# A change to a kernel

A Trainium2 kernel in raw Bass. Each change is traced through the code before it is run; then its result is given, and at the end why.

## The inputs

From the reference program:

~~~python
kernel_name = 'mk_decoder_preln_d1_seqx_r8_83f4bb'
~~~

The reference program's inputs, by name, type and shape:

~~~text
x: float32 [64, 64, 128]
ctx_768: float32 [64, 64, 96]
L0_attn_key: float32 [4, 256, 128]
L0_attn_value: float32 [4, 256, 128]
L0_attn_in_proj_weight: float32 [384, 128]
L0_attn_out_proj_weight: float32 [128, 128]
L0_xattn_Wq: float32 [128, 128]
L0_xattn_bq: float32 [128]
L0_xattn_Wk: float32 [96, 128]
L0_xattn_bk: float32 [128]
L0_xattn_Wv: float32 [96, 128]
L0_xattn_bv: float32 [128]
L0_xattn_W1: float32 [128, 256]
L0_xattn_b1: float32 [256]
L0_xattn_W2: float32 [256, 128]
L0_xattn_b2: float32 [128]
L0_ffn_wq: float32 [128, 128]
L0_ffn_wk: float32 [128, 128]
L0_ffn_wv: float32 [128, 128]
L0_ffn_wo: float32 [128, 128]
L0_ffn_w_router: float32 [128, 8]
L0_ffn_wg: float32 [8, 128, 384]
L0_ffn_wu: float32 [8, 128, 384]
L0_ffn_wd: float32 [8, 384, 128]
L0_ffn_g1: float32 [128]
L0_ffn_g2: float32 [128]
~~~

## The kernel

This version passes the check below. Parts that the changes do not touch are left out, as marked.

~~~python
from contextlib import ExitStack
import numpy as np
import concourse.bass as bass
from concourse import mybir
F32 = mybir.dt.float32
BF16 = mybir.dt.bfloat16
I32 = mybir.dt.int32
U32 = mybir.dt.uint32
ALU = mybir.AluOpType
ACT = mybir.ActivationFunctionType
AX = mybir.AxisListType
P = 128
BATCH, SEQ, E, CE = 64, 64, 128, 96
HEADS, D = 16, 8
TOKENS = BATCH * SEQ
TILE, SUB = 512, 4
TILES = TOKENS // TILE
SUBS = TOKENS // P
EXPERTS, HIDDEN = 8, 384
# ... lines 20 to 23 left out
VW = HEADS * (D + 1)
PAD = 48
JOBS = 6
ITERS = TILES // 2
C_ID, C_ROT, C_LOW, C_COS, C_SIN, C_MASK, C_IOTA, C_BLK = 0, 128, 256, 384, 448, 512, 576, 584
C_ALL = C_BLK + BLOCKS
N_LOADS = 23
EXPORT = 3 * 16
def constants():
    c = np.zeros((P, C_ALL), np.float32)
    c[:, C_ID:C_ID + P] = np.eye(P)
    half = D // 2
    for o in range(P):
        d = o % D
        if d < half:
            c[o + half, C_ROT + o] = -1.0
        else:
            c[o - half, C_ROT + o] = 1.0
    c[:, C_LOW:C_LOW + P] = np.triu(np.ones((P, P)), 1)
    inv = 1.0 / 10000.0 ** (np.arange(0, D, 2, dtype=np.float32) / D)
    freqs = np.einsum("i,j->ij", np.arange(SEQ, dtype=np.float32), inv)
    emb = np.concatenate([freqs, freqs], axis=-1)
    c[:, C_COS:C_COS + SEQ] = np.tile(np.cos(emb).T, (HEADS, 1))
    c[:, C_SIN:C_SIN + SEQ] = np.tile(np.sin(emb).T, (HEADS, 1))
    q, k = np.arange(P)[:, None] % SEQ, np.arange(SEQ)[None, :]
    c[:, C_MASK:C_MASK + SEQ] = np.where(k > q, -1e30, 0.0)
# ... lines 50 to 71 stand in the diff
    return (j % JOBS) // 2
def wait(eng, sem, value):
    if not (isinstance(value, int) and value <= 0):
        eng.wait_ge(sem, value)
def build(nc, a, out):
    with ExitStack() as ctx:
        _build(nc, ctx, a, out)
def _build(nc, ctx, a, out):
    def sb(name, shape, dt=F32):
        return ctx.enter_context(nc.sbuf_tensor(name, shape, dt))
    def sem(name):
        return ctx.enter_context(nc.semaphore(name))
# ... lines 84 to 101 left out
    xin = [sb(f"xin{r}", [P, SUB, E]) for r in range(2)]
    cin = [sb(f"cin{r}", [P, SUB, CE]) for r in range(2)]
    xres = [sb(f"xres{r}", [P, SUB, E]) for r in range(2)]
    fres = [sb(f"fres{r}", [P, SUB, E]) for r in range(2)]
    xh = sb("xh", [P, SUB, E])
    hn = sb("hn", [P, SUB, E])
    hres = sb("hres", [P, SUB, E])
    base = sb("base", [P, SUB, E])
    lgs = sb("lgs", [P, SUB, EXPERTS])
    stats = sb("stats", [P, SUB, 6])
    mv = sb("mv", [P, SUB, 2])
    rstd = sb("rstd", [P, SUB])
    rboth = sb("rboth", [P, SUB])
    pt = sb("pt", [P, 4, SUB])
    xT = sb("xT", [P, TILE])
    cT = sb("cT", [CE, TILE])
    oT = sb("oT", [P, TILE])
    h1T = sb("h1T", [P, 2, TILE])
    hT = sb("hT", [P, TILE])
    rope = sb("rope", [P, 2, TILE])
    qT = [sb(f"qT{r}", [P, TILE]) for r in range(2)]
    kS = [sb(f"kS{r}", [P, TILE]) for r in range(2)]
    kbd = [sb(f"kbd{r}", [P, HEADS, TILE]) for r in range(2)]
    vbd = [sb(f"vbd{r}", [P, (2 * SUB + 1) * VW]) for r in range(2)]
    probs = [sb(f"probs{r}", [P, HEADS, SEQ]) for r in range(2)]
    probsT = [sb(f"probsT{r}", [P, HEADS // 2, P]) for r in range(2)]
    rmax = [sb(f"rmax{r}", [P, HEADS]) for r in range(2)]
    rden = sb("rden", [P, HEADS])
    att = [sb(f"att{r}", [P, SUB, E]) for r in range(2)]
    lg_all = sb("lg_all", [P, SUBS, EXPERTS])
    ones = sb("ones", [P, P])
    zrow = sb("zrow", [P, E])
    turn = sb("turn", [P, 1])
    big = EXPERTS * SUBS
    route = kbd[1][:].rearrange("p h t -> p (h t)")
    spare = kbd[0][:].rearrange("p h t -> p (h t)")
    def grid(k):
        return route[:, k * big:(k + 1) * big].rearrange("p (s e) -> p s e", e=EXPERTS)
# ... lines 140 to 152 left out
    def spare_pair(at, n):
        return [spare[:, at + r * n:at + (r + 1) * n] for r in range(2)]
# ... lines 155 to 160 left out
    hn_all = route[:, 16 * big:].rearrange("p (s e) -> p s e", e=E)
    hn_dram = nc.dram_tensor("hn_dram", [P, SUBS, E], F32).ap()
    base_dram = nc.dram_tensor("base_dram", [P, SUBS, E], F32).ap()
    xs_dram = nc.dram_tensor("xs_dram", [BLOCKS * P, E], F32).ap()
# ... lines 165 to 172 stand in the diff
    pool_const = sem("pool_const")
    const_ready = sem("const_ready")
    setup_filled = sem("setup_filled")
    setup_drained = sem("setup_drained")
    x_loaded = [sem(f"x_loaded{r}") for r in range(2)]
    ctx_loaded = [sem(f"ctx_loaded{r}") for r in range(2)]
    kbd_loaded = [sem(f"kbd_loaded{r}") for r in range(2)]
    scores_ready = sem("scores_ready")
    rmax_ready = sem("rmax_ready")
    centered = sem("centered")
# ... lines 183 to 199 stand in the diff
    sel_ready = sem("sel_ready")
    ranks_ready = sem("ranks_ready")
    gap_ready = sem("gap_ready")
    weight_ready = sem("weight_ready")
# ... lines 204 to 220 left out
    def steps_before(i, j):
        return 4 + i * sum(steps.values()) + sum(steps[x] for x in range(1, j))
    def pair_no(i, j, p):
        return i * (JOBS * SUB) + j * SUB + p
    def tile_no(i, j):
        return 2 * i + 2 * (j // JOBS) + j % 2
    def tile_turn(i, j):
        return i + j // JOBS
    def job_turn(i, j):
        return 3 * i + j // 2
    def norm_index(i, j, which):
        if which == "pre":
            return j + 1 if isinstance(i, int) and i == 0 and j <= 1 else norms_before(i, j - 1) + 1
# ... lines 234 to 244 stand in the diff
        slot(0, 0)
        with eng.Fori(0, ITERS - 1) as i:
            for j in range(1, JOBS + 1):
# ... lines 248 to 265 stand in the diff
        def step(ins):
            n[0] += 1
            ins.then_inc(dve_chain, 1)
            dve.wait_ge(dve_chain, n[0])
        iota = const[:, C_IOTA:C_IOTA + EXPERTS].unsqueeze(1).broadcast_to([P, SUBS, EXPERTS])
        def wide(x):
            return x.unsqueeze(2).broadcast_to([P, SUBS, EXPERTS])
        dve.wait_ge(exported, EXPORT * (TILES + 1))
        for src, top, idx, oh in ((lg_all[:], top0, idx0, oh0), (second, top1, idx1, oh1)):
            step(V.reduce_max(top, src, AX.X))
            step(V.tensor_tensor(less, src, wide(top), ALU.is_lt))
# ... lines 277 to 281 left out
        V.tensor_tensor(sel3, oh0, oh1, ALU.add).then_inc(sel_ready, 1)
# ... lines 283 to 287 left out
        src, dst = scan0, scan1
        for k in (1, 2, 4, 8, 16):
            V.tensor_copy(dst[:, 0:k, :], src[:, 0:k, :])
            step(V.tensor_tensor(dst[:, k:, :], src[:, k:, :], src[:, 0:SUBS - k, :], ALU.add))
            src, dst = dst, src
# ... lines 293 to 314 left out
        V.tensor_scalar(expert_of[:], past_sum, float(EXPERTS - 1), None, ALU.min).then_inc(pos_ready, 1)
# ... lines 316 to 342 left out
    def experts_sp(sp):
        sp.wait_ge(scattered, 16 * 2 * SUBS)
# ... lines 345 to 348 left out
        def load(j, r):
            sp.dma_start(xb[r], one(xs_b, j)).then_inc(xb_loaded[r], 16)
        load(0, 0)
        load(1, 1)
        def step(j, r):
            if there(j + 2):
                sp.wait_ge(xbT_filled, j + 1)
                load(j + 2, r)
            if there(j - 1):
                sp.wait_ge(y_copied, j)
                sp.dma_start(one(ys_b, j - 1), yb[1 - r]).then_inc(ys_stored[1 - r], 16)
        blocks(sp, step)
        sp.wait_ge(y_copied, BLOCKS)
        sp.dma_start(one(ys_b, BLOCKS - 1), yb[(BLOCKS - 1) % 2]).then_inc(ys_stored[(BLOCKS - 1) % 2], 16)
        sp.dma_start(hn_all, base_dram).then_inc(base_loaded, 16)
        for t in range(TILES):
            sp.wait_ge(summed, (t + 1) * SUB)
            sp.dma_start(out_t[t], hn_all[:, t * SUB:(t + 1) * SUB, :]).then_inc(stored, 16)
        sp.wait_ge(stored, 16 * TILES)
    def experts_pe(pe):
# ... lines 369 to 372 left out
        def expert(j):
            at = expert_of[0:1, j:j + 1] if isinstance(j, int) else expert_of[0:1, bass.ds(j, 1)]
            return pe.value_load(at, min_val=0, max_val=EXPERTS - 1)
        def rows_T(j, r, half):
            pe.wait_ge(xb_loaded[r], half * 16 + 16)
            wait(pe, xbT_copied, j)
            nc.tensor.transpose(x_bank, xb[r], ident).then_inc(xbT_filled, 1)
        def gate_up(j, r):
            pe.wait_ge(xbT_copied, j + 1)
            wait(pe, h_ready, j - 1)
# ... lines 383 to 387 left out
        def hidden_T(j, r):
            pe.wait_ge(h_ready, j + 1)
            wait(pe, hbT_copied, j - 1)
# ... lines 391 to 393 left out
        def down(j, r):
            pe.wait_ge(hbT_copied, j + 1)
            wait(pe, y_copied, j)
# ... lines 397 to 416 left out
    def experts_act(act):
        def rows_out(j, r):
            act.wait_ge(xbT_filled, j + 1)
            wait(act, gu_filled, j - 1)
# ... lines 421 to 423 left out
        def step(j, r):
            act.wait_ge(gu_filled, j + 1)
            wait(act, h_ready, j - 1)
# ... lines 427 to 430 left out
            wait(act, y_filled, j - 1)
            nc.scalar.activation(hbT[r], h_bank[r], ACT.Copy, scale=0.5).then_inc(hbT_copied, 1)
        blocks(act, step)
    def experts_dve(dve):
        V = nc.vector
        def copy_y(j, r, half):
            dve.wait_ge(y_filled, j + 1)
            wait(dve, ys_stored[r], half * 16)
            V.tensor_scalar(yb[r], y_bank, 1.0, None, ALU.mult).then_inc(y_copied, 1)
        def step(j, r):
            dve.wait_ge(tanh_ready, j + 1)
            V.scalar_tensor_tensor(th[r], th[r], 1.0, g_bank[r], ALU.add, ALU.mult).then_inc(gated, 1)
            wait(dve, hbT_filled, j - 1)
            dve.wait_ge(gated, j + 1)
            V.tensor_tensor(hh[r], th[r], u_bank[r], ALU.mult).then_inc(h_ready, 1)
# ... lines 446 to 460 left out
        V = nc.vector
# ... lines 462 to 481 left out
    def _(sp):
        def load_tile(t, r):
            sp.dma_start(xin[r][:], dyn(x_t, t)).then_inc(x_loaded[r], 16)
            sp.dma_start(cin[r][:], dyn(c_t, t)).then_inc(ctx_loaded[r], 16)
# ... lines 486 to 499 left out
        assert len(loads) == N_LOADS
        for dst, src in loads:
            sp.dma_start(dst, src).then_inc(weights_loaded, 16)
        load_tile(0, 0)
        load_tile(1, 1)
        gu = w_gu[:].rearrange("p (e k h) -> p e k h", e=EXPERTS, k=2)
        sp.dma_start(gu[:, :, 0, :], a["L0_ffn_wg"].rearrange("x p h -> p x h")).then_inc(gate_up_loaded, 16)
        sp.dma_start(gu[:, :, 1, :], a["L0_ffn_wu"].rearrange("x p h -> p x h")).then_inc(gate_up_loaded, 16)
        wd_v = w_d[:].rearrange("p c (x e) -> p c x e", x=EXPERTS)
        for c in range(HC):
            sp.dma_start(wd_v[:, c], a["L0_ffn_wd"][:, c * P:(c + 1) * P, :].rearrange("x p e -> p x e"))\
# ... lines 511 to 517 stand in the diff
            t = tile_no(i, j)
            wait(sp, export_ready, t + 1)
            sl = slice(t * SUB, t * SUB + SUB) if isinstance(t, int) else bass.ds(t * SUB, SUB)
            sp.dma_start(hn_dram[:, sl, :], hn[:]).then_inc(exported, 16)
            sp.dma_start(base_dram[:, sl, :], base[:]).then_inc(exported, 16)
            sp.dma_start(lg_all[:, sl, :], lgs[:]).then_inc(exported, 16)
        sp.wait_ge(pool_const, 1)
        sp.sem_inc(exported, EXPORT)
        sp.dma_start(xs_dram.rearrange("(b p) e -> p b e", p=P),
                     zrow[:].unsqueeze(1).broadcast_to([P, BLOCKS, E])).then_inc(xs_cleared, 16)
# ... lines 528 to 534 stand in the diff
            if j in (5, 6):
                export(i, j - 1)
        walk(sp, slot)
        export(ITERS - 1, JOBS - 1)
        sp.wait_ge(exported, EXPORT * (TILES + 1))
        sp.wait_ge(scores_ready, TILES * 3 * SUB)
        sp.dma_start(hn_all, hn_dram).then_inc(hn_loaded, 16)
        experts_sp(sp)
    @block.tensor
    def _(pe):
        mm = nc.tensor.matmul
        def setup():
            pe.wait_ge(weights_loaded, 16 * N_LOADS)
            for k in range(4):
                last = nc.tensor.transpose(ps_g[:, k * P:(k + 1) * P], raw[:, k, :], ident)
# ... lines 550 to 552 left out
            for k in range(2):
                last = nc.tensor.transpose(ps_g[:, k * P:(k + 1) * P], w_f[:, k, :], ident)
            last.then_inc(setup_filled, 1)
            pe.wait_ge(setup_drained, 2)
            for k in range(2):
                last = mm(ps_g[:, k * P:(k + 1) * P], rawT[:, k, :], const[:, C_ROT:C_ROT + P],
# ... lines 559 to 595 stand in the diff
                    last = mm(ps_g[:, s * P:(s + 1) * P], oT[:, s * P:(s + 1) * P], w, start=True, stop=True)
            elif name in ("h0", "h1"):
                k = int(name[1])
                last = mm(ps_g[:], w1[:, k * P:(k + 1) * P], oT[:], start=True, stop=True)
            elif name == "ff":
                for s in range(SUB):
                    for k in range(2):
                        last = mm(ps_g[:, s * P:(s + 1) * P], h1T[:, k, s * P:(s + 1) * P], w2[:, k, :],
                                  start=(k == 0), stop=(k == 1))
            elif name == "lg":
                for s in range(SUB):
                    last = mm(ps_g[:, s * EXPERTS:(s + 1) * EXPERTS], hT[:, s * P:(s + 1) * P], w_r[:],
# ... lines 608 to 626 stand in the diff
                for b in range(2):
                    rows = slice(SEQ * b, SEQ * b + SEQ)
                    o = ps_s[half][rows, 8 * g:8 * g + 8, :]
                    if causal:
                        mm(o, identb[:, rows], maskb[:].unsqueeze(1).broadcast_to([P, 8, SEQ]),
                           start=True, stop=False)
                for b in range(2):
                    rows = slice(SEQ * b, SEQ * b + SEQ)
                    o = ps_s[half][rows, 8 * g:8 * g + 8, :]
                    tok = (2 * p + b) * SEQ
                    last = mm(o, qT[r][:, tok:tok + SEQ], kbd[r][:, 8 * g:8 * g + 8, tok:tok + SEQ],
                              start=not causal, stop=True)
            last.then_inc(scores_ready, 1)
        def transpose_probs(i, j, p):
            n = pair_no(i, j, p)
            pe.wait_ge(probs_ready, n + 1)
            flat = probs[p % 2][:].rearrange("p h k -> p (h k)")
            for g in range(2):
                wait(pe, probsT_copied, 2 * n + g - 1)
                for k in range(4):
                    c = (4 * g + k) * P
                    last = nc.tensor.transpose(ps_t[g][:, k, :], flat[:, c:c + P], ident)
                last.then_inc(probsT_filled, 1)
# ... lines 650 to 684 stand in the diff
    @block.scalar
    def _(act):
        def exps(i, j, p):
            n = pair_no(i, j, p)
            act.wait_ge(centered, n + 1)
# ... lines 690 to 707 stand in the diff
                ins = nc.scalar.activation(cT[:], ps_g[0:CE, :], ACT.Copy)
            elif name == "oT" and kind == 1:
                ins = nc.scalar.activation(oT[:], ps_g[:], ACT.Identity, bias=cols[:, 2:3])
            elif name == "oT":
                ins = nc.scalar.activation(oT[:], ps_g[:], ACT.Copy)
            elif name == "hT":
                ins = nc.scalar.activation(hT[:], ps_g[:], ACT.Copy)
            elif name in ("h0", "h1"):
                k = int(name[1])
                ins = nc.scalar.activation(h1T[:, k, :], ps_g[:], ACT.Relu, bias=cols[:, 3 + k:4 + k])
            elif name == "q":
                ins = (nc.scalar.activation(qT[r][:], ps_g[:], ACT.Identity, bias=cols[:, 0:1]) if kind == 1
                       else nc.scalar.activation(qT[r][:], ps_g[:], ACT.Copy))
# ... lines 721 to 727 stand in the diff
        act.wait_ge(setup_filled, 2)
        nc.scalar.activation(rawT[:].rearrange("p a b -> p (a b)"), ps_g[:, 0:2 * P], ACT.Copy)\
          .then_inc(setup_drained, 1)
        act.wait_ge(setup_filled, 3)
# ... lines 732 to 747 stand in the diff
    @block.vector
    def _(dve):
        V = nc.vector
        def softmax_shift(i, j, p):
            n = pair_no(i, j, p)
            dve.wait_ge(scores_ready, n + 1)
            V.reduce_max(rmax[p % 2][:], ps_s[p % 2][:], AX.X).then_inc(rmax_ready, 1)
            wait(dve, probsT_filled, 2 * (n - 1))
            dve.wait_ge(rmax_ready, n + 1)
# ... lines 757 to 768 stand in the diff
            dve.wait_ge(rden_ready, n + 1)
# ... lines 770 to 777 stand in the diff
            wait_plain(stats_ready, m)
# ... lines 779 to 784 stand in the diff
                    if centre:
                        last = V.tensor_scalar(dst[:, s, :], src[:, s, :], mv[:, s, 0:1], factor[:, s:s + 1],
                                               ALU.subtract, ALU.mult)
                    else:
                        last = V.tensor_scalar(dst[:, s, :], src[:, s, :], factor[:, s:s + 1], None, ALU.mult)
            last.then_inc(normed, 1)
# ... lines 791 to 872 stand in the diff
        for k in range(2):
            V.tensor_scalar(w_f[:, k, :], rawf[:, k, :], cols[:, 5:6], None, ALU.mult)
# ... lines 875 to 906 stand in the diff
    @block.gpsimd
    def _(pool):
        G = nc.gpsimd
# ... lines 910 to 920 left out
        for r in range(2):
            v = vbd[r][:, 0:2 * SUB * VW].rearrange("p (b k c) -> p b k c", b=2 * SUB, k=HEADS // 2)
            for q in range(2):
                rows = slice(SEQ * q, SEQ * q + SEQ)
                last = G.memset(v[rows, :, :, q * (D + 1) + D:q * (D + 1) + D + 1], 1.0)
        last.then_inc(pool_const, 1)
        def chain(k0):
            count = [k0]
            def step(out_, x, y, op):
                wait(pool, pool_step, count[0])
# ... lines 931 to 954 left out
        G.tensor_scalar(w_gu[:], w_gu[:], cols[:, 6:7], None, ALU.mult).then_inc(gate_up_ready, 1)
        def slot(i, j):
# ... lines 957 to 959 left out
            if j in (1, 2):
                layer_norm(k0, m, False)
                pool.wait_ge(normed, m)
                G.tensor_tensor(xres[j - 1][:], xres[j - 1][:], b2[:].unsqueeze(1).broadcast_to([P, SUB, E]),
                                ALU.add).then_inc(b2_added, 1)
# ... lines 965 to 994 left out
~~~

## The check

Each version is built for the chip and then run in the instruction-level simulator with its race detector on. The run must end, and the outputs must be finite and agree with the reference within bounds. A version can fail by a data race, a semaphore race, a deadlock, NaN or inf, wrong values, a read of memory that it has not written, or a refusal by the build. The simulator fills memory that was never written with NaN and refuses most reads of bytes that still belong to an earlier tile. The race detector takes semaphore waits and drains, with what follows from them, as order. Queue order serves between TensorE's matmuls and transposes, except in the row-tile case below; on another engine it does not order a compute instruction's write after an earlier compute instruction's read, whatever the distance. It also counts as data races, when nothing orders them, two engines on one PSUM bank and 32-partition quadrant, reads included; two matmuls from different row tiles of one tiling mode into one bank and quadrant; and two Pool instructions in which different Q7 cores both read or both write the same 16 partitions, the cores being counted from each operand's start partition. A wait on an engine's compute instruction covers its earlier compute instructions. Most reads of SBUF or PSUM bytes last written under another tensor's name are refused, padding included.

## Change 1, to the kernel above

~~~diff
--- before.py
+++ after.py
@@ -50,22 +50,56 @@
     c[:, C_IOTA:C_IOTA + EXPERTS] = np.arange(EXPERTS)
     c[:, C_BLK:C_BLK + BLOCKS] = np.arange(BLOCKS)
     return c
-SLOT_FIRST = (("xT", "k"), ("q",), ("v0", "v1"), ())
-SLOT_A = (("oT", "wo", "cT"), ("k", "v0", "v1"), ("xT", "q"), ())
-SLOT_B = (("oT", "h0", "h1", "ff"), (), ("xT", "k", "kr"), ("q", "qr", "v0", "v1"))
-SLOT_C = (("oT", "wo"), ("xT", "k"), ("q", "v0", "v1"), ("hT", "lg"))
-SLOTS = {1: SLOT_A, 2: SLOT_A, 3: SLOT_B, 4: SLOT_B, 5: SLOT_C, 6: SLOT_C}
+SLOT_FIRST = ((("xT",), ("k",), ()), (("q",), ("v0",), ()), (("v1",), (), ()), ((), (), ()))
+SLOT_A = ((("cT",), ("oT", "k"), ("wo", "st")), (("v0", "ap"), ("xT",), ("v1",)),
+          (("q",), (), ()), ((), (), ()))
+SLOT_B = (((), ("oT",), ("h0", "h1")), (("ff", "st"), (), ("ap",)),
+          (("xT",), ("k",), ("kr",)), (("q",), ("qr",), ("v0", "v1")))
+SLOT_C = ((("st",), ("oT",), ("ap",)), (("xT", "wo"), ("k", "st2"), ("q",)),
+          (("v0", "ap2"), ("hT",), ("v1",)), (("lg",), (), ()))
+SLOTS = {0: SLOT_FIRST, 1: SLOT_A, 2: SLOT_A, 3: SLOT_B, 4: SLOT_B, 5: SLOT_C, 6: SLOT_C}
 PRE0 = ("xT", "k", "q", "v0", "v1")
-POST = {0: ("oT", "wo"), 1: ("oT", "h0", "h1", "ff"), 2: ("oT", "wo", "hT", "lg")}
-N_SLOT = {j: sum(len(c) for c in SLOTS[j]) for j in SLOTS}
-N_ITER = sum(N_SLOT.values())
-N_FIRST = len(PRE0) + sum(len(c) for c in SLOT_FIRST)
+POST = {0: ("oT", "wo"), 1: ("oT", "h0", "h1", "ff"), 2: ("oT", "wo", "st2", "ap2", "hT", "lg")}
+TAIL = ("oT", "wo", "st2", "ap2", "hT", "lg")
+ON_DVE_ONLY = ("st", "ap", "st2", "ap2")
+def ring_uses(j, last=False):
+    post = () if j == 0 else POST[((j - 1) % JOBS) // 2]
+    for p in range(SUB):
+        for place in range(3):
+            if place == 2 and p > 0:
+                yield p, place, "att"
+            for name in SLOTS[j][p][place]:
+                if name in post or not last:
+                    yield p, place, name
+    yield SUB - 1, 3, "att"
+def count(uses):
+    return sum(name not in ON_DVE_ONLY for _, _, name in uses)
+N_SLOT = {j: count(ring_uses(j)) for j in SLOTS}
+N_ITER = sum(N_SLOT[j] for j in range(1, JOBS + 1))
+N_FIRST = len(PRE0) + N_SLOT[0]
+assert N_ITER % 2 == 0
 NORMS = {1: 1, 2: 1, 3: 1, 4: 1, 5: 2, 6: 2}
 NORMS_ITER, NORMS_FIRST = sum(NORMS.values()), 2
-def glue_before(i, j):
-    if j == 0:
-        return len(PRE0)
-    return N_FIRST + i * N_ITER + sum(N_SLOT[x] for x in range(1, j))
+class Use:
+    def __init__(self, i, c):
+        self.i, self.c, self.bank = i, c, c % 2
+    def filled(self):
+        return self.i * N_ITER + (self.c + 1)
+    def before_in_bank(self):
+        return self.i * (N_ITER // 2) + self.c // 2
+    def drained(self):
+        return self.i * (N_ITER // 2) + (self.c // 2 + 1)
+def use_of(i, j, p, place, name, last=False):
+    base = len(PRE0) if j == 0 else N_FIRST + sum(N_SLOT[x] for x in range(1, j))
+    n = 0
+    for step in ring_uses(j, last):
+        if step == (p, place, name):
+            return Use(i, base + n)
+        n += step[2] not in ON_DVE_ONLY
+    raise ValueError(name)
+def named_use(i, j, name, last=False):
+    p, place, _ = next(x for x in ring_uses(j, last) if x[2] == name)
+    return use_of(i, j, p, place, name, last)
 def norms_before(i, j):
     return NORMS_FIRST + i * NORMS_ITER + sum(NORMS[x] for x in range(1, j))
 def kind_of(j):
@@ -165,8 +199,8 @@
     ys_dram = nc.dram_tensor("ys_dram", [BLOCKS * P, E], F32).ap()
     ps_s = [ctx.enter_context(nc.psum_tensor(f"ps_s{r}", [P, HEADS, SEQ], F32)) for r in range(2)]
     ps_t = [ctx.enter_context(nc.psum_tensor(f"ps_t{r}", [P, 4, P], F32)) for r in range(2)]
-    ps_o = ctx.enter_context(nc.psum_tensor("ps_o", [P, 512], F32))
-    ps_g = ctx.enter_context(nc.psum_tensor("ps_g", [P, 512], F32))
+    ring = [ctx.enter_context(nc.psum_tensor(f"ring{r}", [P, 512], F32)) for r in range(2)]
+    ps_o, ps_g = ring
     weights_loaded = sem("weights_loaded")
     gate_up_loaded = sem("gate_up_loaded")
     pool_clear = sem("pool_clear")
@@ -183,17 +217,15 @@
     probs_ready = sem("probs_ready")
     probsT_filled = sem("probsT_filled")
     probsT_copied = sem("probsT_copied")
-    out_ready = sem("out_ready")
     rden_ready = sem("rden_ready")
-    heads_ready = sem("heads_ready")
-    glue_filled = sem("glue_filled")
-    glue_drained = sem("glue_drained")
+    ring_filled = sem("ring_filled")
+    ring_drained = [sem(f"ring_drained{r}") for r in range(2)]
     stats_ready = sem("stats_ready")
     mv_ready = sem("mv_ready")
     pool_step = sem("pool_step")
     normed = sem("normed")
     b2_added = sem("b2_added")
-    roped = sem("roped")
+    rotated = sem("rotated")
     exported = sem("exported")
     export_ready = sem("export_ready")
     dve_chain = sem("dve_chain")
@@ -234,11 +266,6 @@
         if isinstance(i, int) and i == ITERS - 1:
             return norms_before(i, JOBS - 1) + (1 if j == JOBS - 2 else 2)
         return norms_before(i, j + 1) + 2
-    def key_uses(i, j):
-        if isinstance(i, int) and i == 0 and j <= 1:
-            return glue_before(0, 0) * j + 2
-        flat = sum(SLOTS[j - 1], ())
-        return glue_before(i, j - 1) + flat.index("kr" if kind_of(j) == 2 else "k") + 1
     def is_last(i, j):
         return isinstance(i, int) and i == ITERS - 1 and j == JOBS - 1
     def walk(eng, slot):
@@ -248,18 +275,35 @@
                 slot(i, j)
         for j in range(1, JOBS):
             slot(ITERS - 1, j)
-    def glue_uses(i, j, p):
-        chunks = SLOT_FIRST if j == 0 else SLOTS[j]
+    def steps_at(i, j, p, place):
         post = () if j == 0 else POST[kind_of(j - 1)]
-        if is_last(i, j):
-            chunks = [[name for name in c if name in post] for c in chunks]
-        n = glue_before(i, j) + sum(len(c) for c in chunks[:p])
-        for k, name in enumerate(chunks[p]):
-            yield n + k, name, j - 1 if name in post else j + 1
-    def tail_uses():
-        n = glue_before(ITERS - 1, JOBS - 1) + len(POST[2])
-        for k, name in enumerate(POST[2]):
-            yield n + k, name, JOBS - 1
+        last = is_last(i, j)
+        for name in SLOTS[j][p][place]:
+            if name in post:
+                yield use_of(i, j, p, place, name, last), name, j - 1
+            elif not last:
+                yield use_of(i, j, p, place, name), name, j + 1
+    def att_use(i, j, p):
+        place = (p + 1, 2) if p < SUB - 1 else (p, 3)
+        return use_of(i, j, *place, "att", is_last(i, j))
+    def source(i, j, name):
+        if name in TAIL[0:2] + ("h0", "h1", "hT", "ff", "lg"):
+            if isinstance(i, int) and i == ITERS - 1 and j == JOBS - 1:
+                return tail_use(name)
+            return named_use(i, j + 1, name, is_last(i, j + 1))
+        if isinstance(i, int) and i == 0 and j == 0:
+            return Use(0, PRE0.index(name))
+        return named_use(i, j - 1, name)
+    def att_before(i, j, p):
+        if p >= 2:
+            return att_use(i, j, p - 2)
+        if j == 1:
+            return Use(i, N_FIRST - 2 + p)
+        return att_use(i, j - 1, p + 2)
+    def tail_use(name):
+        names = [x for x in TAIL if x not in ON_DVE_ONLY]
+        c = N_FIRST + sum(N_SLOT[x] for x in range(1, JOBS - 1)) + count(ring_uses(JOBS - 1, True))
+        return Use(ITERS - 1, c + names.index(name))
     def route_dve(dve):
         V = nc.vector
         n = [0]
@@ -511,7 +555,11 @@
               .then_inc(gate_up_loaded, 16)
         def spread_keys(i, j):
             r = j % 2
-            sp.wait_ge(glue_drained, key_uses(i, j))
+            if kind_of(j) == 2:
+                sp.wait_ge(rotated, 2 * tile_no(i, j) + 1)
+            else:
+                u = source(i, j, "k")
+                sp.wait_ge(ring_drained[u.bank], u.drained())
             for h in range(HEADS):
                 sp.dma_start(kbd[r][D * h:D * h + D, h, :], kS[r][D * h:D * h + D, :]).then_inc(kbd_loaded[r], 16)
         def export(i, j):
@@ -528,7 +576,8 @@
         spread_keys(0, 0)
         def slot(i, j):
             if j in (3, 4) and not (isinstance(i, int) and i == ITERS - 1):
-                wait(sp, glue_drained, glue_before(i, j))
+                u = named_use(i, j - 2, "q")
+                sp.wait_ge(ring_drained[u.bank], u.drained())
                 load_tile(2 * i + 2 + (j - 3), j - 3)
             if not is_last(i, j):
                 spread_keys(i, j + 1)
@@ -559,37 +608,53 @@
                           start=True, stop=True)
             last.then_inc(setup_filled, 1)
             pe.wait_ge(setup_drained, 3)
-        def transposes(src, rows=P):
+        def transposes(ps_g, src, rows=P):
             for s in range(SUB):
                 last = nc.tensor.transpose(ps_g[0:rows, s * P:(s + 1) * P], src[:, s, :], ident)
             return last
-        def values(src, w, half):
+        def values(ps_g, src, w, half):
             for b in range(SUB):
                 col = (half * SUB + b) * SEQ
                 for q in range(2):
                     last = mm(ps_g[SEQ * q:SEQ * q + SEQ, b * P:(b + 1) * P], src[:, col:col + SEQ], w,
                               start=True, stop=True)
             return last
-        def use(n, name, i, j):
+        def copied(i, j, name):
+            u = source(i, j, name)
+            pe.wait_ge(ring_drained[u.bank], u.drained())
+        def use(u, name, i, j):
             kind = kind_of(j)
             r = j % 2
+            if name in ON_DVE_ONLY:
+                return
             if name == "xT":
                 pe.wait_ge(normed, norm_index(i, j, "pre"))
-            if name == "hT":
+            elif name == "hT":
                 pe.wait_ge(normed, norm_index(i, j, "post"))
-            if name == "oT":
-                pe.wait_ge(heads_ready, pair_no(i, j, SUB - 1) + 1)
-            if name == "cT":
+            elif name == "oT":
+                u3 = att_use(i, j, SUB - 1)
+                pe.wait_ge(ring_drained[u3.bank], u3.drained())
+            elif name == "cT":
                 pe.wait_ge(ctx_loaded[r], 16 * (tile_turn(i, j) + 1))
-            wait(pe, glue_drained, n)
+            elif name in ("wo", "h0", "h1"):
+                copied(i, j, "oT")
+            elif name == "ff":
+                copied(i, j, "h0")
+                copied(i, j, "h1")
+            elif name == "lg":
+                copied(i, j, "hT")
+            else:
+                copied(i, j, "cT" if kind == 1 and name != "q" else "xT")
+            wait(pe, ring_drained[u.bank], u.before_in_bank())
+            ps_g = ring[u.bank]
             if name == "xT":
-                last = transposes(xh)
+                last = transposes(ps_g, xh)
             elif name == "cT":
-                last = transposes(cin[r], CE)
+                last = transposes(ps_g, cin[r], CE)
             elif name == "oT":
-                last = transposes(att[r])
+                last = transposes(ps_g, att[r])
             elif name == "hT":
-                last = transposes(hn)
+                last = transposes(ps_g, hn)
             elif name == "wo":
                 w = w_a[:, 3, :] if kind == 0 else w_f[:, 5, :]
                 for s in range(SUB):
@@ -608,19 +673,22 @@
                               start=True, stop=True)
             elif name in ("v0", "v1"):
                 src, w = {0: (xT, w_a[:, 2, :]), 1: (cT, w_x[0:CE, 2, :]), 2: (xT, w_f[:, 2, :])}[kind]
-                last = values(src, w, int(name[1]))
+                last = values(ps_g, src, w, int(name[1]))
             else:
                 w = {(0, "q"): w_a[:, 0, :], (0, "k"): w_a[:, 1, :], (1, "q"): w_x[:, 0, :],
                      (1, "k"): w_x[0:CE, 1, :], (2, "q"): w_f[:, 0, :], (2, "k"): w_f[:, 1, :],
                      (2, "qr"): w_f[:, 3, :], (2, "kr"): w_f[:, 4, :]}[kind, name]
                 last = mm(ps_g[:], w, (cT if kind == 1 and name == "k" else xT)[:], start=True, stop=True)
-            last.then_inc(glue_filled, 1)
+            last.then_inc(ring_filled, 1)
         def scores(i, j, p):
             n = pair_no(i, j, p)
             r, half = j % 2, p % 2
             if p == 0:
                 pe.wait_ge(kbd_loaded[r], 16 * HEADS * (job_turn(i, j) + 1))
-                pe.wait_ge(glue_drained, glue_before(i, j))
+                if kind_of(j) == 2:
+                    pe.wait_ge(rotated, 2 * tile_no(i, j) + 2)
+                else:
+                    copied(i, j, "q")
             wait(pe, centered, n - 1)
             causal = kind_of(j) != 1
             for g in range(2):
@@ -650,35 +718,47 @@
         def attend(i, j, p):
             n = pair_no(i, j, p)
             r = j % 2
-            wait(pe, heads_ready, n)
+            u = att_use(i, j, p)
             pe.wait_ge(probsT_copied, 2 * n + 2)
             if p == 0:
-                pe.wait_ge(glue_drained, glue_before(i, j))
-            o = ps_o[:, 0:2 * (VW + PAD)].rearrange("p (b c) -> p b c", b=2)
+                for name in ("v0", "v1"):
+                    if j != 1:
+                        copied(i, j, name)
+            wait(pe, ring_drained[u.bank], u.before_in_bank())
+            o = ring[u.bank][:, 0:2 * (VW + PAD)].rearrange("p (b c) -> p b c", b=2)
             for k in range(HEADS // 2):
                 c = 2 * (D + 1) * k
                 v = vbd[r][:, 2 * p * VW + c:2 * p * VW + c + 2 * VW].rearrange("p (b c) -> p b c", b=2)
                 last = mm(o[:, :, c:c + PAD], probsT[p % 2][:, k, :], v[:, :, 0:PAD], start=True, stop=True)
-            last.then_inc(out_ready, 1)
+            last.then_inc(ring_filled, 1)
         setup()
         for k, name in enumerate(PRE0):
-            use(k, name, 0, 0)
+            use(Use(0, k), name, 0, 0)
         scores(0, 0, 0)
         def slot(i, j):
             for p in range(SUB):
                 if p < SUB - 1:
                     scores(i, j, p + 1)
+                for u, name, jj in steps_at(i, j, p, 0):
+                    use(u, name, i, jj)
                 transpose_probs(i, j, p)
-                for n, name, jj in glue_uses(i, j, p):
-                    use(n, name, i, jj)
-                attend(i, j, p)
+                for u, name, jj in steps_at(i, j, p, 1):
+                    use(u, name, i, jj)
+                if p > 0:
+                    attend(i, j, p - 1)
+                for u, name, jj in steps_at(i, j, p, 2):
+                    use(u, name, i, jj)
+            attend(i, j, SUB - 1)
             if not is_last(i, j):
                 scores(i, j + 1, 0)
         walk(pe, slot)
-        for n, name, j in tail_uses():
-            use(n, name, ITERS - 1, j)
+        for name in TAIL:
+            if name not in ON_DVE_ONLY:
+                use(tail_use(name), name, ITERS - 1, JOBS - 1)
         pe.wait_ge(sel_ready, 1)
-        pe.wait_ge(glue_drained, glue_before(ITERS - 1, JOBS - 1) + 2 * len(POST[2]))
+        for name in ("hT", "lg"):
+            u = tail_use(name)
+            pe.wait_ge(ring_drained[u.bank], u.drained())
         mm(ps_g[:, 0:SUBS * EXPERTS], const[:, C_LOW:C_LOW + P], sel[:], start=True, stop=True)
         mm(ps_g[:, 256:512], ones[:], sel[:], start=True, stop=True).then_inc(ranks_ready, 1)
         experts_pe(pe)
@@ -690,18 +770,20 @@
             nc.scalar.activation(probs[p % 2][:], probs[p % 2][:], ACT.Exp, scale=SCALE).then_inc(probs_ready, 1)
         def copy_probsT(i, j, p):
             n = pair_no(i, j, p)
-            wait(act, out_ready, n - 1)
+            if not (isinstance(n, int) and n < 2):
+                act.wait_ge(ring_filled, att_before(i, j, p).filled())
             for g in range(2):
                 act.wait_ge(probsT_filled, 2 * n + g + 1)
                 nc.scalar.activation(probsT[p % 2][:, 4 * g:4 * g + 4, :], ps_t[g][:], ACT.Copy)\
                   .then_inc(probsT_copied, 1)
-        def use(n, name, i, j):
+        def use(u, name, i, j):
             kind, r = kind_of(j), j % 2
-            if name in ("wo", "ff", "lg", "v0", "v1", "qr", "kr") or (kind == 2 and name in ("q", "k")):
+            if name in ("wo", "ff", "lg", "v0", "v1", "qr", "kr") + ON_DVE_ONLY or (kind == 2 and name in ("q", "k")):
                 return
             if name == "k":
                 wait(act, kbd_loaded[r], 16 * HEADS * job_turn(i, j))
-            act.wait_ge(glue_filled, n + 1)
+            act.wait_ge(ring_filled, u.filled())
+            ps_g = ring[u.bank]
             if name == "xT":
                 ins = nc.scalar.activation(xT[:], ps_g[:], ACT.Copy)
             elif name == "cT":
@@ -721,7 +803,7 @@
             elif name == "k":
                 ins = (nc.scalar.activation(kS[r][:], ps_g[:], ACT.Identity, bias=cols[:, 1:2]) if kind == 1
                        else nc.scalar.activation(kS[r][:], ps_g[:], ACT.Copy))
-            ins.then_inc(glue_drained, 1)
+            ins.then_inc(ring_drained[u.bank], 1)
         act.wait_ge(weights_loaded, 16 * N_LOADS)
         act.wait_ge(setup_filled, 1)
         nc.scalar.activation(w_a[:].rearrange("p a b -> p (a b)"), ps_g[:], ACT.Copy).then_inc(setup_drained, 1)
@@ -732,16 +814,19 @@
         nc.scalar.activation(w_f[:, 3:5, :].rearrange("p a b -> p (a b)"), ps_g[:, 0:2 * P], ACT.Copy)\
           .then_inc(setup_drained, 1)
         for k, name in enumerate(PRE0):
-            use(k, name, 0, 0)
+            use(Use(0, k), name, 0, 0)
         def slot(i, j):
             for p in range(SUB):
                 exps(i, j, p)
+                for u, name, jj in steps_at(i, j, p, 0):
+                    use(u, name, i, jj)
                 copy_probsT(i, j, p)
-                for n, name, jj in glue_uses(i, j, p):
-                    use(n, name, i, jj)
+                for place in (1, 2):
+                    for u, name, jj in steps_at(i, j, p, place):
+                        use(u, name, i, jj)
         walk(act, slot)
-        for n, name, j in tail_uses():
-            use(n, name, ITERS - 1, j)
+        for name in TAIL:
+            use(None if name in ON_DVE_ONLY else tail_use(name), name, ITERS - 1, JOBS - 1)
         act.wait_ge(gap_ready, 1)
         nc.scalar.activation(w1st[:], gap[:], ACT.Exp).then_inc(weight_ready, 1)
         experts_act(act)
@@ -757,12 +842,14 @@
             V.tensor_tensor(probs[p % 2][:], ps_s[p % 2][:],
                             rmax[p % 2][:].unsqueeze(2).broadcast_to([P, HEADS, SEQ]), ALU.subtract)\
              .then_inc(centered, 1)
-        def normalise(n, r, p):
-            dve.wait_ge(out_ready, n + 1)
+        def normalise(i, j, p):
+            n, r, u = pair_no(i, j, p), j % 2, att_use(i, j, p)
+            dve.wait_ge(ring_filled, u.filled())
             halves = []
             for b in range(2):
                 rows = slice(SEQ * b, SEQ * b + SEQ)
-                o = ps_o[rows, b * (VW + PAD):b * (VW + PAD) + VW].rearrange("p (h c) -> p h c", h=HEADS)
+                at = b * (VW + PAD)
+                o = ring[u.bank][rows, at:at + VW].rearrange("p (h c) -> p h c", h=HEADS)
                 halves.append((rows, o))
                 last = V.reciprocal(rden[rows, :], o[:, :, D])
             last.then_inc(rden_ready, 1)
@@ -770,8 +857,8 @@
             for rows, o in halves:
                 last = V.tensor_tensor(att[r][rows, p, :].rearrange("p (h d) -> p h d", h=HEADS), o[:, :, 0:D],
                                        rden[rows, :].unsqueeze(2).broadcast_to([SEQ, HEADS, D]), ALU.mult)
-            last.then_inc(heads_ready, 1)
-        def norm(m, factors_at, src, pieces):
+            last.then_inc(ring_drained[u.bank], 1)
+        def stats_of(m, src):
             for s in range(SUB):
                 last = V.bn_stats(stats[:, s, :], src[:, s, :])
             last.then_inc(stats_ready, 1)
@@ -779,6 +866,7 @@
             for s in range(SUB):
                 last = V.bn_aggr(mv[:, s, :], stats[:, s, :])
             last.then_inc(mv_ready, 1)
+        def apply(factors_at, src, pieces):
             dve.wait_ge(pool_step, factors_at)
             for dst, factor, centre in pieces:
                 for s in range(SUB):
@@ -791,82 +879,83 @@
         def wait_plain(sem_, value):
             dve.wait_ge(sem_, value)
             V.tensor_copy(turn[:], small[:, 0:1])
-        def pre_norm(i, j):
+        def pre_stats(i, j):
             kind, r = kind_of(j), j % 2
-            m = norm_index(i, j, "pre")
-            at = 2 * (j + 1) if isinstance(i, int) and i == 0 and j <= 1 else steps_before(i, j - 1)
-            if not (isinstance(i, int) and i == 0 and j <= 1):
-                at = at + (7 if kind == 2 else 2)
             if kind == 0:
                 dve.wait_ge(x_loaded[r], 16 * (tile_turn(i, j) + 1))
-                norm(m, at, xin[r], ((xh, rstd, True),))
-            elif kind == 1:
-                norm(m, at, xres[r], ((xh, rstd, True),))
             else:
-                norm(m, at, xres[r], ((fres[r], rstd, True), (xh, rboth, True)))
-        def values_out(n, i, j, half):
+                u = source(i, j - 2, "wo" if kind == 1 else "ff")
+                dve.wait_ge(ring_drained[u.bank], u.drained())
+            stats_of(norm_index(i, j, "pre"), (xin if kind == 0 else xres)[r])
+        def pre_apply(i, j):
+            kind, r = kind_of(j), j % 2
+            if isinstance(i, int) and i == 0 and j <= 1:
+                at = 2 * (j + 1)
+            else:
+                at = steps_before(i, j - 1) + (7 if kind == 2 else 2)
+            src = (xin if kind == 0 else xres)[r]
+            apply(at, src, ((fres[r], rstd, True), (xh, rboth, True)) if kind == 2 else ((xh, rstd, True),))
+        def values_out(u, i, j, half):
             r = j % 2
-            dve.wait_ge(glue_filled, n + 1)
+            dve.wait_ge(ring_filled, u.filled())
+            ps_g = ring[u.bank]
             v = vbd[r][:, 4 * half * VW:4 * (half + 1) * VW].rearrange("p (b k c) -> p b k c", b=4, k=HEADS // 2)
             ps = ps_g[:].rearrange("p (b k c) -> p b k c", b=4, k=HEADS // 2)
             for q in range(2):
                 rows = slice(SEQ * q, SEQ * q + SEQ)
                 last = V.tensor_copy(v[rows, :, :, q * (D + 1):q * (D + 1) + D], ps[rows, :, :, q * D:q * D + D])
-            last.then_inc(glue_drained, 1)
+            last.then_inc(ring_drained[u.bank], 1)
         def table(c):
             return const[:, c:c + SEQ].unsqueeze(1).broadcast_to([P, 2 * SUB, SEQ])
         def by_seq(ap):
             return ap.rearrange("p (b q) -> p b q", q=SEQ)
-        def use(n, name, i, j):
+        def use(u, name, i, j):
             kind, r = kind_of(j), j % 2
-            if name in ("v0", "v1"):
-                values_out(n, i, j, int(name[1]))
-            elif name == "wo" and kind == 0:
-                dve.wait_ge(glue_filled, n + 1)
-                V.tensor_tensor(xres[r][:], ps_g[:].rearrange("p (s e) -> p s e", s=SUB), xin[r][:], ALU.add)\
-                 .then_inc(glue_drained, 1)
-                dve.wait_ge(glue_drained, n + 1)
-                pre_norm(i, j + 2)
-            elif name == "ff":
-                dve.wait_ge(b2_added, tile_no(i, j) + 1)
-                dve.wait_ge(glue_filled, n + 1)
-                V.tensor_tensor(xres[r][:], ps_g[:].rearrange("p (s e) -> p s e", s=SUB), xres[r][:], ALU.add)\
-                 .then_inc(glue_drained, 1)
-                dve.wait_ge(glue_drained, n + 1)
-                pre_norm(i, j + 2)
-            elif name == "wo":
-                dve.wait_ge(glue_filled, n + 1)
-                V.tensor_tensor(hres[:], ps_g[:].rearrange("p (s e) -> p s e", s=SUB), fres[r][:], ALU.add)\
-                 .then_inc(glue_drained, 1)
-            elif name == "lg":
-                dve.wait_ge(glue_filled, n + 1)
-                V.tensor_copy(lgs[:].rearrange("p s e -> p (s e)"), ps_g[:, 0:SUB * EXPERTS])\
-                 .then_inc(glue_drained, 1)
-                dve.wait_ge(glue_drained, n + 1)
-                V.tensor_tensor(base[:], hres[:], xres[r][:], ALU.add).then_inc(export_ready, 1)
-            elif kind == 2 and name in ("q", "k"):
-                dve.wait_ge(glue_filled, n + 1)
-                V.tensor_tensor(by_seq(rope[:, 0, :]), by_seq(ps_g[:]), table(C_COS), ALU.mult)\
-                 .then_inc(glue_drained, 1)
-            elif name in ("qr", "kr"):
-                dve.wait_ge(glue_filled, n + 1)
-                V.tensor_tensor(by_seq(rope[:, 1, :]), by_seq(ps_g[:]), table(C_SIN), ALU.mult)\
-                 .then_inc(roped, 1)
-                dve.wait_ge(roped, 2 * tile_no(i, j) + (1 if name == "kr" else 2))
-                if name == "kr":
-                    wait(dve, kbd_loaded[r], 16 * HEADS * job_turn(i, j))
-                dst = (qT if name == "qr" else kS)[r]
-                ins = V.tensor_tensor(dst[:], rope[:, 0, :], rope[:, 1, :], ALU.add)
-                ins.then_inc(glue_drained, 1)
-        def rms_norm(i, j):
-            t = tile_no(i, j)
-            dve.wait_ge(exported, EXPORT * (t + 1))
-            m = norm_index(i, j, "post")
+            if name == "st":
+                pre_stats(i, j)
+            elif name == "ap":
+                pre_apply(i, j)
+            elif name == "st2":
+                wo = source(i, j, "wo")
+                dve.wait_ge(ring_drained[wo.bank], wo.drained())
+                stats_of(norm_index(i, j, "post"), hres)
+            elif name == "ap2":
+                dve.wait_ge(exported, EXPORT * (tile_no(i, j) + 1))
+                apply(rms_at(i, j), hres, ((hn, rstd, False),))
+            elif name in ("v0", "v1"):
+                values_out(u, i, j, int(name[1]))
+            elif name in ("wo", "ff", "lg", "qr", "kr") or (kind == 2 and name in ("q", "k")):
+                if name == "ff":
+                    dve.wait_ge(b2_added, tile_no(i, j) + 1)
+                dve.wait_ge(ring_filled, u.filled())
+                ps_g = ring[u.bank]
+                drained = ring_drained[u.bank]
+                by_sub = ps_g[:].rearrange("p (s e) -> p s e", s=SUB)
+                if name == "wo" and kind == 0:
+                    V.tensor_tensor(xres[r][:], by_sub, xin[r][:], ALU.add).then_inc(drained, 1)
+                elif name == "ff":
+                    V.tensor_tensor(xres[r][:], by_sub, xres[r][:], ALU.add).then_inc(drained, 1)
+                elif name == "wo":
+                    V.tensor_tensor(hres[:], by_sub, fres[r][:], ALU.add).then_inc(drained, 1)
+                elif name == "lg":
+                    V.tensor_copy(lgs[:].rearrange("p s e -> p (s e)"), ps_g[:, 0:SUB * EXPERTS]).then_inc(drained, 1)
+                    dve.wait_ge(drained, u.drained())
+                    V.tensor_tensor(base[:], hres[:], xres[r][:], ALU.add).then_inc(export_ready, 1)
+                elif name in ("q", "k"):
+                    V.tensor_tensor(by_seq(rope[:, 0, :]), by_seq(ps_g[:]), table(C_COS), ALU.mult)\
+                     .then_inc(drained, 1)
+                else:
+                    V.tensor_tensor(by_seq(rope[:, 1, :]), by_seq(ps_g[:]), table(C_SIN), ALU.mult)\
+                     .then_inc(drained, 1)
+                    dve.wait_ge(drained, u.drained())
+                    if name == "kr":
+                        wait(dve, kbd_loaded[r], 16 * HEADS * job_turn(i, j))
+                    dst = (qT if name == "qr" else kS)[r]
+                    V.tensor_tensor(dst[:], rope[:, 0, :], rope[:, 1, :], ALU.add).then_inc(rotated, 1)
+        def rms_at(i, j):
             if isinstance(i, int) and i == ITERS - 1:
-                at = steps_before(i, JOBS - 1) + (4 if j == JOBS - 2 else 8)
-            else:
-                at = steps_before(i, j + 1) + 6
-            norm(m, at, hres, ((hn, rstd, False),))
+                return steps_before(i, JOBS - 1) + (4 if j == JOBS - 2 else 8)
+            return steps_before(i, j + 1) + 6
         dve.wait_ge(weights_loaded, 16 * N_LOADS)
         V.tensor_copy(identb[:], ident)
         V.tensor_copy(maskb[:], const[:, C_MASK:C_MASK + SEQ])
@@ -875,32 +964,27 @@
         V.tensor_scalar(w_f[:, 2, :], w_f[:, 2, :], cols[:, 5:6], None, ALU.mult)
         V.tensor_scalar(w_r[:], w_r[:], cols[:, 6:7], None, ALU.mult).then_inc(const_ready, 1)
         dve.wait_ge(pool_const, 1)
-        pre_norm(0, 0)
+        pre_stats(0, 0)
+        pre_apply(0, 0)
         for k, name in enumerate(PRE0):
-            use(k, name, 0, 0)
-        pre_norm(0, 1)
+            use(Use(0, k), name, 0, 0)
+        pre_stats(0, 1)
+        pre_apply(0, 1)
         def slot(i, j):
             for p in range(SUB):
                 softmax_shift(i, j, p)
-                n = pair_no(i, j, p)
+                for u, name, jj in steps_at(i, j, p, 0):
+                    use(u, name, i, jj)
+                for u, name, jj in steps_at(i, j, p, 1):
+                    use(u, name, i, jj)
                 if p > 0:
-                    normalise(n - 1, j % 2, p - 1)
-                elif j > 0:
-                    normalise(n - 1, (j - 1) % 2, SUB - 1)
-                if p == 0 and j in (5, 6) and not is_last(i, j):
-                    pre_norm(i, j + 1)
-                for m, name, jj in glue_uses(i, j, p):
-                    use(m, name, i, jj)
-                if p == 2 and j in (5, 6):
-                    dve.wait_ge(glue_drained, glue_before(i, j) + 2)
-                    rms_norm(i, j - 1)
+                    normalise(i, j, p - 1)
+                for u, name, jj in steps_at(i, j, p, 2):
+                    use(u, name, i, jj)
+            normalise(i, j, SUB - 1)
         walk(dve, slot)
-        normalise(pair_no(ITERS - 1, JOBS - 1, SUB - 1), (JOBS - 1) % 2, SUB - 1)
-        for n, name, j in tail_uses():
-            use(n, name, ITERS - 1, j)
-            if name == "wo":
-                dve.wait_ge(glue_drained, n + 1)
-                rms_norm(ITERS - 1, j)
+        for name in TAIL:
+            use(None if name in ON_DVE_ONLY else tail_use(name), name, ITERS - 1, JOBS - 1)
         route_dve(dve)
         experts_dve(dve)
         combine_dve(dve)
~~~

### Trace

1. The hunks in order.
- Tables: new `SLOT_*` with three places per `p`; `ring_uses`, `Use`, `use_of`, `named_use` count uses `c`, with bank `c % 2`.
- `ps_o`, `ps_g` become `ring[0]`, `ring[1]`, same shapes.
- `out_ready`, `heads_ready`, `glue_*`, `roped` give way to `ring_filled`, `ring_drained[2]`, `rotated`.
- `key_uses` goes; `steps_at`, `att_use`, `source`, `att_before`, `tail_use` arrive.
- SP: new waits before `spread_keys` and `load_tile`.
- PE: `use` and `attend` write `ring[u.bank]`; `attend` runs one `p` later.
- ACT: `copy_probsT` waits on `att_before`; drains per bank.
- DVE: `norm` splits into `stats_of` and `apply`; `normalise` reads the ring; the slot is reordered.

2. Counts. `PRE0` is c=0..4. Slot 0: xT5, k6, q7, v0 8, att0 9, v1 10, att1 11, att2 12, att3 13, so `N_FIRST`=14. `SLOT_A` has 9 named uses plus 4 att = 13; `SLOT_B` 11+4=15; `SLOT_C` 9+4=13. `N_ITER`=82, even, so the assert holds. Banks alternate, so `c // 2` is the number of earlier uses in the use's own bank.

3. Slot (0,1), c: cT14, oT15, k16, wo17, v0 18, xT19, att0 20, v1 21, q22, att1 23, att2 24, att3 25. That is 12 by hand against 13. Recount of `SLOT_A`: cT, oT, k, wo, v0, xT, v1, q = 8, so `N_SLOT`=12. `SLOT_B`: oT, h0, h1, ff, xT, k, kr, q, qr, v0, v1 = 11, 15. `SLOT_C`: oT, xT, wo, k, q, v0, hT, v1, lg = 9, 13. Step 2 is corrected: `N_ITER`=24+30+26=80, still even.

4. Can each bank's drain count be met out of order? PE fills use c only after `wait(pe, ring_drained[u.bank], u.before_in_bank())`, so a bank has one pending drain. `ring_filled` is incremented by PE alone. PE order matches `ring_uses`: places 0, 1, then `attend(p-1)`, then place 2, and `attend(SUB-1)` last. ACT and DVE each drain a bank alone for one use.

5. `att_before`. For j=1, `Use(i, N_FIRST-2+p)` is c=12, 13: att2 and att3 of slot 0 at i=0. For i≥1 it is c=92, 93 of the trip before; slot 6 starts at 14+12+12+15+15+13=81 and ends at 93 with att2 92, att3 93. The values agree.

6. `attend` skips `copied(v0/v1)` when j=1. Who orders `vbd[1]`? At (0,1): v0 is c=8, v1 c=10, both bank 0. att0 is c=20, bank 0, and waits for 10 drains, which covers c=10. For i≥1, slot 6: oT81, xT82, wo83, k84, q85, v0 86, att0 87, hT88, v1 89, lg90. The next att0 is c=100; bank 0 covers v0 86. v1 89 is bank 1; PE waited past it when filling c=91. Covered. `scores(i,6,0)` and `source(i,6,·)` use `named_use(i,5,·)`, which is valid.

7. Deadlock in slot A, p=0. PE: cT14, `transpose_probs` (ACT's `exps` comes first), oT15 (att3 drained by DVE at the end of the previous slot), k16, wo17. ACT follows: exps, cT, `copy_probsT`, oT, k. DVE: shift, wo, st. p=1: PE v0 18, then xT19 waits `normed`; DVE does shift(1), v0, ap, which needs only Pool. `scores(p+1)` waits `centered` n-1, earlier on DVE. No cycle appears here.

8. Which job do `st` and `ap` serve? They are not in `post`, so `steps_at` gives j+1. In slot 1, `pre_stats(i,2)` waits `source(i,0,"wo")`, which is `named_use(i,1,"wo")`, c=17. In slot 3, `source(i,2,"ff")` is slot 3's ff. Both match.

9. Shared `stats`, `mv`, `rstd` in `SLOT_C`. DVE order: st (p0), ap (p0), wo, st2 (p1), ap2 (p2). Norm order is pre, then post, as `norm_index` counts. st2 rewrites `stats` and `mv` after ap reads `mv`. Is that write ordered? `apply` ends with `then_inc(normed, 1)`, and no printed DVE line waits on `normed`. But st2 waits for wo's drain, a later DVE instruction, which covers ap. In slot A the next st waits likewise on its wo. Slot 5's st (kind 0) waits only `x_loaded`, but `rden_ready` waits in `normalise` lie between. Pool's side of `layer_norm` is left out.

10. `xh` rewritten by ap after PE read it in the previous xT: DVE has since waited `ring_filled` for later uses. Closed.

11. Last trip, i=3. Slot 5 filtered: oT, wo, att0, hT, lg, att1..3, with st2 and ap2. Base is 14+12+12+15+15=68, count 8, so the tail is oT76, wo77, hT78, lg79. In slot 5, `source(3,4,"oT")` passes `is_last(3,5)`=True. `att_before(3,5,0)` uses slot 4, unfiltered. The final rank matmuls write `ps_g`=`ring[1]` after waits on hT (bank 0) and lg (bank 1). The nested `use` rebinds `ps_g` only locally. `steps_before(i,5)+4` is kept from `rms_norm`.

12. `load_tile` in slot j=3 waits only for q of slot j-2=1 (c=22, bank 0, drained by ACT). It overwrites `xin[0]` and `cin[0]`. `cin[0]` was read by cT14, earlier on PE. `xin[0]` was read by DVE in wo17 (bank 1); PE filled xT19 after that drain, and q22 follows. The `apply` on `xin[0]` precedes wo on DVE. For j=4: slot 2 is c=26..37, the same shape. Closed.

13. `rope` reuse. Slot 3: k writes `rope[:,0]`, kr writes `rope[:,1]`, then the add reads both and increments `rotated`. Next, q writes `rope[:,0]` on DVE. Is that write after the add's read? Before, the add incremented `glue_drained`, PE waited for it, and q's `glue_filled` wait carried the order. Slot 3 starts at c=38: oT38, h0 39, h1 40, ff41, att0 42, xT43, k44, att1 45, kr46, q47, qr48, att2 49. q47 is bank 1 and waits only for att1's drain; kr's drain now comes from the sine multiply, before the add. On DVE, between the add (p2, place 2) and q's write (p3, place 0) stands only `softmax_shift(i,3,3)`. It waits `scores_ready`, issues `reduce_max`, then `dve.wait_ge(rmax_ready, n + 1)`. That instruction comes after the add on DVE, so the wait covers the add. The reverse gap, qr's add to the next k, spans several such waits.

14. `kS`, `qT`, `cT`, `xT`, `oT` rewrites. cT14 at place 0 of slot 2 (c=26) follows slot 1's v1 on PE. xT19 overwrites `xT` after its readers in slot 0. `kS[r]` waits `kbd_loaded`. `kbd[r]` rewritten by SP for job j+1: last read by scores of job j-1, issued before k on PE. Kind 2 `rotated` values 2t+1, 2t+2 keep kr before qr.

15. `att[r]`: `normalise` writes it after oT of job j-2 read it, covered by `ring_filled`. `vbd[r]` writes in slot j follow attends of job j-1 on PE. `hn` in ap2 waits `exported`; `lgs` and `base` come later on DVE. `hres`: wo of slot 6 follows slot 5's `base` add, with DVE self-waits between. `rden`: normalise(2) and normalise(3) in slot A stand adjacent. At p=3 DVE runs `normalise(i,j,2)`, empty place 2, then `normalise(i,j,3)`. The second's `V.reciprocal(rden...)` overwrites `rden`, which the first's multiplies read. Its only wait is `ring_filled` for att3 (c=25, bank 1). PE fills c=25 after att1's drain (c=23) only, not att2's (c=24, bank 0). The removed `wait(pe, heads_ready, n)` and the intervening `softmax_shift` both gave that order before. In slot 0 the pair is c=12, 13; att3 waits for c=11 and `probsT_copied` 8, which traces to `centered` of pair 3, earlier than normalise(2). Nothing orders the write after the read.

16. Weighing. Counts, banks and waits close elsewhere, and `rope` is saved by `rmax_ready`. The `rden` write-after-read on DVE in step 15 is unordered on every schedule and is met at the end of slot (0,0). The forecast is a data race on `rden`.

Verdict before the run: it fails with a data race (chance of passing: 5 in 100).

### Result

The version failed with a data race.

~~~text
RaceCondition: Single-core race (core 0)
WRITE(rden) without proper synchronization with prior op READ(rden) which is DVE instruction #59, but this WRITE is only synchronized with DVE instructions through #58.
Prior Instruction I-4437 : DVE TensorTensor wait:S[rden_ready]>=3 out=[dt.float32@att0_set+256:[[512, 64], [1, 128]]] in=[dt.float32@ring0_set:[[512, 64], [9, 16], [1, 8]], dt.float32@rden_set:[[16, 64], [1, 16], [0, 8]]] op=AluOpType.mult 
Current Instruction I-4440 : DVE Reciprocal wait:S[ring_filled]>=14 out=[dt.float32@rden_set:[[16, 64], [1, 16]]] in=[dt.float32@ring1_set+8:[[512, 64], [9, 16]]] 
~~~

## Trying a fix

Step 15 found this. Read #59, after `rden_ready` 3, is the first multiply of `normalise(0, 0, 2)`; the `ring_filled` 14 write is `normalise(0, 0, 3)`. Waiting for att2's own drain supplies the order; every slot shares this line, and no new buffer is needed.

~~~diff
--- before.py
+++ after.py
@@ -845,4 +845,7 @@
         def normalise(i, j, p):
             n, r, u = pair_no(i, j, p), j % 2, att_use(i, j, p)
+            if p == SUB - 1:
+                before = att_use(i, j, p - 1)
+                dve.wait_ge(ring_drained[before.bank], before.drained())
             dve.wait_ge(ring_filled, u.filled())
             halves = []
~~~

The added wait names the second multiply of pair 2, already issued on DVE, so it covers both reads of `rden` and cannot deadlock. Slot (0,0) waits for 7 drains of bank 0. Later drains of that bank follow through PE's `before_in_bank` wait, so the count is no semaphore race. Other pairs have `rmax_ready` between. The remaining risk is a later fault that the early stop hid, perhaps in Pool's left-out lines. Chance of passing: 77 in 100.

The patched version passed the check.

The run confirms that the added DVE wait removes the race and that the stop had hidden no second fault; the patched version was not run on a chip. The patch cures the fault: both att2 multiplies finish before `rden` is rewritten. It keeps the whole change and adds one DVE wait in each slot. PE could instead wait in `attend` for att2's drain before filling att3, which would hold back its matmuls too.

## Why change 1 failed

The rule comes from the check: outside TensorE, queue order does not order a compute instruction's write after an earlier compute instruction's read. Before the change, `wait(pe, heads_ready, n)` in `attend` ordered each `normalise` call after the one before it. The `rmax_ready` wait of `softmax_shift` did so too, except before the last call, the one after `walk`. The change took the first wait away and left no `softmax_shift` between the calls for att2 and att3.

The Trainium skill, "VectorE: DVE Perf Modes", measures stale same-engine reads after writes. That is the opposite order, so harm on a chip is unsettled (not run).

The trace in hindsight. Step 15 decided it.

False steps:
- Step 2: "9 named uses plus 4 att = 13" and "`N_ITER`=82". The values are 8, 12 and 80, as step 3 corrected.
- Step 6: "q85, v0 86, att0 87, hT88, v1 89, lg90". The order is att0 85, q86, v0 87, hT88, att1 89, v1 90, lg91. So v0 is bank 1 and v1 is bank 0. Both remain covered: v0 by filling c=89, v1 by c=100's wait.
- Step 11: "hT, lg, att1..3". The order is hT71, att1 72, lg73; the count of 8 holds.
- Step 14: "cT14 at place 0 of slot 2 (c=26)". cT14 is slot 1's; slot 2's is cT26. The order claimed holds.

Step 9 rested on Pool's left-out `layer_norm` lines.

To carry over. When a reordering puts two calls that share a single scratch buffer next to each other on one engine other than TensorE, or replaces one drain semaphore by one per bank, find the wait that covers the first call's last read before the second call's write.
